# A change to a kernel

A Trainium2 kernel in raw Bass. Each change is traced through the code before it is run; then its result is given, and at the end why.

## The inputs

From the reference program:

~~~python
kernel_name = 'mk_decoder_postln_d1_seqx_r4_299f48'
~~~

The reference program's inputs, by name, type and shape:

~~~text
x: float32 [8, 512, 256]
ctx_1024: float32 [8, 64, 256]
L0_attn_ln_g: float32 [256]
L0_attn_ln_b: float32 [256]
L0_attn_W_in: float32 [1024, 256]
L0_attn_conv_w: float32 [512, 4]
L0_attn_conv_b: float32 [512]
L0_attn_W_x: float32 [48, 512]
L0_attn_W_dt: float32 [512, 16]
L0_attn_dt_bias: float32 [512]
L0_attn_A_log: float32 [512, 16]
L0_attn_D: float32 [512]
L0_attn_W_out: float32 [256, 512]
L0_xattn_Wq: float32 [256, 256]
L0_xattn_Wk: float32 [256, 256]
L0_xattn_Wv: float32 [256, 256]
L0_xattn_gru_wih: float32 [768, 256]
L0_xattn_gru_whh: float32 [768, 256]
L0_xattn_gru_bih: float32 [768]
L0_xattn_gru_bhh: float32 [768]
L0_xattn_slot_norm_w: float32 [256]
L0_xattn_input_norm_w: float32 [256]
L0_ffn_W_fc: float32 [1024, 256]
L0_ffn_W_proj: float32 [256, 1024]
~~~

## The kernel

This version passes the check below. Parts that the changes do not touch are left out, as marked.

~~~python
from contextlib import ExitStack
import concourse.bass as bass
from concourse import mybir
F32 = mybir.dt.float32
BF16 = mybir.dt.bfloat16
ALU = mybir.AluOpType
ACT = mybir.ActivationFunctionType
AX = mybir.AxisListType
P = 128
BATCH, L, E = 8, 512, 256
DIN, NS, DTR, KC = 512, 16, 16, 4
M = 64
F = 4 * E
NI = 3
ET, DT, FT, TT = E // P, DIN // P, F // P, L // P
BC = 2 * NS
PAIRS = NS // 2
GROUPS = DT * PAIRS
LAG = 2
SCALE = float(E) ** -0.5
LN_EPS, RMS_EPS = 1e-5, 1e-6
BETA, THRESHOLD, STEPS = 0.9, 1.0, 5
HR = 3
LN_EXP = "natural_log_exp_and_others"
COLS = {}
_at = 0
for _name, _n in (("conv_w", DT * KC), ("conv_b", DT), ("dt_bias", DT), ("A_log", DT * NS), ("D", DT),
                  ("bih", 6), ("bhh", 6), ("slot_w", ET), ("input_w", ET), ("ln_g", ET), ("ln_b", ET)):
    COLS[_name] = slice(_at, _at + _n)
    _at += _n
NCOLS = _at
COUNTS = """
next_stat next_aggr next_ve next_rs next_norm next_full xnT_ready u_full pre_full upad_zero uacc_ready conv_step uth_ready u_ready
z_full zth_ready sz_ready bc_split dtin_ready sp_abs sp_exp sp_ln dt_ready dtu_ready da_zero yt_ready yback_full
cb_full cb_ready bcb_full da_ready mul_done scan_done hc_done hsum_done ypost_done yz_done
op_half op_full res_done post_stat post_aggr post_ve post_rs post_norm post_full hT_loaded
c_sq c_ve c_rs c_norm x_full pnT_ready g_ready vw_ready sq_ready lnss_done rsb_done sc_done mx_done nmx_done ex_done
rz_done an0_done lnv_done rt_done eps_done newton_done an_done trz_ready nh_ready v1_done v2_done n_ready d_done e_done h_done
xs_done x2_stat x2_aggr x2_ve x2_rs x2_norm x2T_ready
f_full unit_read f_sq fd_full spike x2_kept out_res out_stat out_aggr out_ve out_rs out_norm
xin_load xres_load ctx_load out_store
""".split()
def decoder_layer(nc, x, ctx_in, cols_d, w_inT, w_xT, w_dtT, w_outT, wq_d, wk_d, wv_d, wihT, whhT, w_fcT, w_prT, out):
    with ExitStack() as ctx:
        def sb(name, shape, dt=F32):
            return ctx.enter_context(nc.sbuf_tensor(name, shape, dt))
        def ps(name, shape):
            return ctx.enter_context(nc.psum_tensor(name, shape, F32))
        w_in = sb("w_in", [P, ET, 2 * DIN])
        w_x = sb("w_x", [P, DT, DTR + 3 * BC])
        w_dt = sb("w_dt", [3 * BC + DTR, DIN])[3 * BC:, :]
        w_out = sb("w_out", [P, DT, E])
        whh = sb("whh", [P, ET, 3 * E])
        wvih = sb("wvih", [P, ET, 3 * E])
        mqk = sb("mqk", [P, ET, E])
# ... lines 56 to 83 left out
        sz = sb("sz", [P, DT, L])
        dt = sb("dt", [P, DT, L])
        dtu = sb("dtu", [P, DT, L])
        cb = sb("cb", [P, NS, L])
        bcs = sb("bcs", [3 * BC, L], BF16)
        x1 = sb("x1", [P, TT, E])
        hT = sb("hT", [P, ET, L])
        x2 = sb("x2", [P, TT, E])
        x2_old = sb("x2_old", [P, TT, E])
        x2T = sb("x2T", [P, ET, L])
        xs = sb("xs", [P, 4, 2 * L])
        tr, tz, nh, nn = (xs[:, j, :] for j in range(4))
        y_sb = sb("y_sb", [P, 2 * L])[:]
        reg_m = sb("reg_m", [P, 4 * L])
        mem, acc = reg_m[:, 0:2 * L], reg_m[:, 2 * L:4 * L]
        hid = reg_m[:].rearrange("p (f t) -> p f t", t=L)
        xres = mem.rearrange("p (i e) -> p i e", e=E)
        cnt = sb("cnt", [P, 2 * L], BF16)[:]
        sc = sb("sc", [M, L])
        an = sb("an", [M, L])
        rt = sb("rt", [M, L])
        gT = sb("gT", [P, ET, M])
        pnT = sb("pnT", [P, ET, M])
        vw = sb("vw", [M, 3 * E])
        ctxt = sb("ctxt", [M, E])
        small = sb("small", [M, 8])
        stats = {n: (sb(f"{n}_st", [P, TT, 6]), sb(f"{n}_mv", [P, TT, 2]), sb(f"{n}_var", [P, TT]),
                     sb(f"{n}_rstd", [P, TT])) for n in ("next", "post", "x2", "out")}
        pb = ps("pb", [P, 4, L])
        py = ps("py", [P, L])
        pc = ps("pc", [P, L])
        px = ps("px", [P, 2, L])
        def c_bank(n):
            return py[:] if n in (1, 3) else pc[:]
        def c_reads_before(n):
            return {2: 1, 3: 2, 4: 3}.get(n, n)
        z_banks = (pc[:], py[:], pb[:, 0, :], pb[:, 1, :])
        s = {n: ctx.enter_context(nc.semaphore(n)) for n in COUNTS}
        late_weights_in = ctx.enter_context(nc.semaphore("late_weights_in"))
        weights_in = ctx.enter_context(nc.semaphore("weights_in"))
        consts_done = ctx.enter_context(nc.semaphore("consts_done"))
        params_done = ctx.enter_context(nc.semaphore("params_done"))
        setup_full = ctx.enter_context(nc.semaphore("setup_full"))
        setup_copied = ctx.enter_context(nc.semaphore("setup_copied"))
        a_done = ctx.enter_context(nc.semaphore("a_done"))
        arrived = ctx.enter_context(nc.semaphore("arrived"))
        resumed = ctx.enter_context(nc.semaphore("resumed"))
        go = ctx.enter_context(nc.semaphore("go"))
        def col(name, j):
            return cols[:, COLS[name].start + j:COLS[name].start + j + 1]
        def tokens(dram, b):
            return dram[bass.ds(b, 1)].rearrange("a (i p) e -> (a p) i e", p=P)
        wq, wk, wv = (xs[:, 0:2, :].rearrange("p a (b t) -> p (a b) t", b=2)[:, j, :].rearrange("p (k n) -> p k n", k=ET) for j in range(3))
        wih = xs[:, 2:4, :].rearrange("p a t -> p (a t)")[:, 0:ET * 3 * E].rearrange("p (k n) -> p k n", k=ET)
        def k_rows(w):
            return w.rearrange("(k p) n -> p k n", p=P)
# ... lines 140 to 142 left out
        MERGE_SLOT = 10
        block = ctx.enter_context(nc.Block())
        def meet(eng, nxt):
            eng.drain().then_inc(arrived, 1)
            eng.wait_ge(go, nxt)
            eng.sem_inc(resumed, 1)
        def iterations(eng, body):
            for i in range(3):
                body(i, True, i >= 1, i >= 2, False)
            with eng.Fori(3, BATCH) as i:
                body(i, True, True, True, True)
            for i in range(BATCH, BATCH + 3):
                body(i, False, i == BATCH, i <= BATCH + 1, True)
        SLOTS = GROUPS + LAG + 1
        SPIKE_OPS = 2 + 3 * (STEPS - 1)
        def chunk_end(g):
            c, r = divmod(g - LAG, PAIRS)
            return c - 1 if 1 <= c <= DT and r == 0 else None
        plan = {}
        def place(position, *steps):
            plan.setdefault(position, []).extend(steps)
        def place_round(k, positions):
            parts = ([("sq", k)], [("norm", k)], [("score", k)], [("gate_h", k, 0)], [("soft", k)], [("colsum", k)], [("renorm", k)],
                     [("gate_x", k, 0), ("gate_h", k, 1), ("gate_x", k, 1)], [("gate_h", k, 2), ("gate_x", k, 2)],
                     [("gate_h", k, 3), ("gate_x", k, 3), ("cand_h", k, 0)],
                     [("cand_h", k, 1), ("cand_x", k, 0), ("cand_x", k, 1)], [("cand", k)], [("update", k)])
            for position, part in zip(positions, parts):
                place(position, *part)
        place("start", ("ctx", 0), ("spike", 0), ("ctx_norm",))
        place("z", ("ctx", 1), ("ctx", 2))
        place("u", ("ctx", 3))
        place("x", *(("spike", n) for n in range(1, 3)))
        place("dt", *(("spike", n) for n in range(3, 6)))
        for n in range(6, SPIKE_OPS):
            place(n - 6, ("spike", n))
        UPS = FT // 2
        units = [(half, *unit) for half in range(2) for unit in [("up", f) for f in range(UPS)] + [("down", i2) for i2 in range(TT)]]
        for position, (half, name, j) in zip((10, 11, 12, 13, 18, 19, 19, 20, 21, 22, 23, 24, 29, 30, 31, 32), units):
            place(position, (name, half, j))
        place_round(0, ("u", "x", "dt", "dt", *range(9)))
        place_round(1, (9, 9, 10, 10, *range(11, 20)))
        place_round(2, (20, 20, 21, 21, *range(22, 31)))
        place(1, ("sp_exp",))
        place(2, ("sp_ln",))
        for c in range(1, DT):
            place(2 * c + 1, ("dt", c))
        place(8, ("out_stats",))
        place(9, ("out_norm",))
        place(26, ("keep_x2",))
        place(27, ("next_stats",))
        place(31, ("final", 0))
        place(32, ("final", 1))
        place(33, ("final", 2), ("final", 3))
        SPIKE_STEPS, FFN_STEPS, MAMBA_STEPS = ("spike", "out_stats", "out_norm"), ("up", "down", "keep_x2"), ("next_stats", "sp_exp", "sp_ln", "dt")
        def reads_before(half, name, j):
            return half * (UPS + TT // 2) + (j if name == "up" else UPS + j // 2)
        def reads_before_slot(g):
            return sum(step[0] == "up" or (step[0] == "down" and step[2] % 2 == 1)
                       for position in range(g) for step in plan.get(position, ()))
        def chunks_back(g):
            return sum(chunk_end(position) is not None for position in range(g + 1))
        def take(position, slot_step, mamba, slots, ffn, spikes):
            for step in plan.get(position, ()):
                kind = step[0]
                if (spikes if kind in SPIKE_STEPS else ffn if kind in FFN_STEPS else mamba if kind in MAMBA_STEPS else slots):
                    if kind in ("up", "down"):
                        slot_step(*step, back=chunks_back(position) if mamba else 0, spikes=spikes, mamba=mamba)
                    else:
                        slot_step(*step, spikes=spikes, ffn=ffn)
        @block.sync
        def _(sp_):
            for dst, src in loads:
                sp_.dma_start(dst[:], src).then_inc(weights_in, 16)
            for dst, src in late_loads:
                sp_.dma_start(dst[:], src).then_inc(late_weights_in, 16)
            sp_.wait_ge(weights_in, 16 * len(loads))
            sp_.wait_ge(arrived, 4)
            sp_.sem_clear(range(s[COUNTS[0]].num, s[COUNTS[-1]].num + 1))
            sp_.sem_clear(arrived)
            sp_.sem_inc(go, 1)
            def body(i, mamba, slots, ffn, spikes):
                waits = []
                if mamba:
                    sp_.dma_start(xin[:], tokens(x, (i + 1) % BATCH)).then_inc(s["xin_load"], 16)
                    if slots:
                        sp_.wait_ge(s["pnT_ready"], 2)
                    sp_.dma_start(ctxt[:], ctx_in[bass.ds(i, 1)].rearrange("a m e -> (a m) e")).then_inc(s["ctx_load"], 16)
                    waits += ["xin_load", "ctx_load"]
                if spikes:
                    sp_.wait_ge(s["out_norm"], TT)
                    sp_.dma_start(tokens(out, i - 3), acc.rearrange("p (i e) -> p i e", e=E)).then_inc(s["out_store"], 16)
                    waits += ["out_store"]
                if mamba:
                    if ffn:
                        sp_.wait_ge(s["fd_full"], 2 * TT)
                    sp_.dma_start(xres, tokens(x, i)).then_inc(s["xres_load"], 16)
                    waits += ["xres_load"]
                for w in waits:
                    sp_.wait_ge(s[w], 16)
                sp_.wait_ge(arrived, 4)
                sp_.sem_clear(range(s[COUNTS[0]].num, s[COUNTS[-1]].num + 1))
                sp_.sem_clear(arrived)
                sp_.sem_inc(go, 1)
            iterations(sp_, body)
        @block.gpsimd
        def _(pool):
            pool.memset(ones[:], 1.0).then_inc(consts_done, 1)
            pool.memset(mhalf[:], -0.5).then_inc(consts_done, 1)
            pool.memset(rms_eps[:], RMS_EPS).then_inc(consts_done, 1)
            pool.memset(ident[:], 0.0).then_inc(consts_done, 1)
# ... lines 253 to 255 left out
            def rstd(name):
                pool.wait_ge(s[f"{name}_ve"], 1)
                pool.tensor_tensor(stats[name][3][:], stats[name][2][:], mhalf[:], ALU.pow).then_inc(s[f"{name}_rs"], 1)
            pool.memset(upad[:, :, 0:KC - 1], 0.0).then_inc(s["upad_zero"], 1)
            rstd("next")
            meet(pool, 1)
            def slot_step(step, k=0, j=0, back=0, ffn=False, spikes=False, mamba=False):
                if (step, k) == ("ctx", 0):
                    pool.wait_ge(s["c_ve"], 1)
                    pool.tensor_tensor(small[:, 2:3], small[:, 1:2], mhalf[0:M, 0:1], ALU.pow).then_inc(s["c_rs"], 1)
                elif step == "cand":
                    pool.wait_ge(s["n_ready"], ET * (k + 1))
                    pool.tensor_tensor(nh, hT[:].rearrange("p a t -> p (a t)"), nn, ALU.subtract).then_inc(s["d_done"], 1)
                elif (step, k) == ("final", 1):
                    rstd("x2")
                elif step == "out_stats":
                    rstd("out")
                elif step == "next_stats":
                    rstd("next")
                elif step == "dt":
                    step_size(k)
            def step_size(c):
                pool.wait_ge(s["sp_ln"], c + 1)
                pool.tensor_tensor(dt[:, c], dt[:, c], sp[:, c], ALU.add).then_inc(s["dt_ready"], 1)
                pool.wait_ge(s["dt_ready"], c + 1)
                pool.tensor_tensor(dtu[:, c], dt[:, c], u2[:, c], ALU.mult).then_inc(s["dtu_ready"], 1)
            def body(i, mamba, slots, ffn, spikes):
                def filler(position):
                    take(position, slot_step, mamba, slots, ffn, spikes)
                for position in ("start", "z", "u", "x"):
                    filler(position)
                if mamba:
                    pool.wait_ge(s["conv_step"], (KC - 1) * DT)
                    pool.wait_ge(s["bc_split"], 5)
                    pool.wait_ge(s["pre_full"], DT + 1)
                    pool.memset(d_a[:, :, :, 0:1], 0.0).then_inc(s["da_zero"], 1)
                    step_size(0)
                filler("dt")
                for g in range(SLOTS):
                    if mamba and g < GROUPS:
                        q = g % PAIRS
                        pool.wait_ge(s["scan_done"], g + 1)
                        pool.wait_ge(s["cb_ready"], 2 * q + 2)
                        pool.tensor_tensor(h[:, g % HR], h[:, g % HR], cb[:, 2 * q:2 * q + 2], ALU.mult).then_inc(s["hc_done"], 1)
                    if mamba and chunk_end(g) is not None:
                        c = chunk_end(g)
                        pool.wait_ge(s["ypost_done"], c + 1)
                        pool.tensor_tensor(yv[:, c], yv[:, c], sz[:, c], ALU.mult).then_inc(s["yz_done"], 1)
                    filler(g)
                if mamba:
                    pool.wait_ge(s["scan_done"], GROUPS)
                    pool.memset(upad[:, :, 0:KC - 1], 0.0).then_inc(s["upad_zero"], 1)
                    rstd("post")
                meet(pool, i + 2)
            iterations(pool, body)
        @block.tensor
        def _(pe):
            def merge_weights():
                pe.wait_ge(late_weights_in, 16 * len(late_loads))
                for e1 in range(ET):
                    for d in range(ET):
                        mm = pe.matmul(px[:, e1, 0:E], wk[:, d, e1 * P:(e1 + 1) * P], wq[:, d, :], start=(d == 0), stop=(d == ET - 1))
                mm.then_inc(setup_full, 1)
                for e1 in range(ET):
                    pe.wait_ge(setup_copied, e1 + 1)
                    for j in range(2):
                        for d in range(ET):
                            mm = pe.matmul(px[:, j, 0:384], wv[:, d, e1 * P:(e1 + 1) * P], wih[:, d, j * 384:(j + 1) * 384],
                                           start=(d == 0), stop=(d == ET - 1))
                    mm.then_inc(setup_full, 1)
            def next_transposes():
                pe.wait_ge(s["next_norm"], TT)
                for e in range(ET):
                    for i2 in range(TT):
                        mm = pe.transpose((pc, py)[e][:, i2 * P:(i2 + 1) * P], xn[:, i2, e * P:(e + 1) * P], ident[:])
                    mm.then_inc(s["next_full"], 1)
            def u_proj(c):
                if c == 0:
                    pe.wait_ge(s["xnT_ready"], ET)
                for e in range(ET):
                    mm = pe.matmul(pb[:, c, :], w_in[:, e, c * P:(c + 1) * P], xnT[:, e], start=(e == 0), stop=(e == ET - 1))
                mm.then_inc(s["u_full"], 1)
# ... lines 338 to 342 left out
            meet(pe, 1)
            def slot_step(step, k=0, j=0, back=0, ffn=False, spikes=False, mamba=False):
                if step == "ctx":
                    if k == 1:
# ... lines 347 to 367 left out
                if step == "norm":
                    pe.wait_ge(s["vw_ready"], 2)
                    if k:
                        pe.wait_ge(s["h_done"], k)
                        pe.wait_ge(s["v2_done"], 2 * k)
                    pe.wait_ge(s["sq_ready"], k + 1)
# ... lines 374 to 408 left out
                elif step == "final":
                    if k == 0:
                        pe.wait_ge(s["h_done"], NI)
                        pe.wait_ge(s["v2_done"], 2 * NI)
                        for i2 in range(TT):
                            for e in range(ET):
# ... lines 415 to 423 left out
            def x_proj():
                pe.wait_ge(s["u_ready"], DT)
                for c in range(DT):
                    mm = pe.matmul(pb[0:3 * BC + DTR, 2, :], w_x[:, c], u2[:, c], start=(c == 0), stop=(c == DT - 1))
                mm.then_inc(s["pre_full"], 1)
            def dt_proj():
                pe.wait_ge(s["dtin_ready"], 1)
                for c in range(DT):
                    if c == 2:
                        pe.wait_ge(s["bc_split"], 2)
                    pe.matmul(pb[:, c, :], w_dt[:, c * P:(c + 1) * P], dtin, start=True, stop=True).then_inc(s["pre_full"], 1)
            def z_proj(c):
                for e in range(ET):
                    mm = pe.matmul(z_banks[c], w_in[:, e, (DT + c) * P:(DT + c + 1) * P], xnT[:, e], start=(e == 0), stop=(e == ET - 1))
                mm.then_inc(s["z_full"], 1)
            def out_proj(c):
                for i2 in range(TT):
                    mm = pe.matmul(pb[:, i2, 0:E], yv[:, c, i2 * P:(i2 + 1) * P], w_out[:, c], start=(c == 0), stop=(c == DT - 1))
                    if c == DT - 1:
                        mm.then_inc(s["op_full"], 1)
                if c == 1:
                    mm.then_inc(s["op_half"], 1)
            def unit_start(half, name, j, back):
                if reads_before(half, name, j):
                    pe.wait_ge(s["unit_read"], reads_before(half, name, j))
                if back:
                    pe.wait_ge(s["ypost_done"], back)
            def ffn_up(half, j, back, mamba):
                if mamba and half == 0 and j == 0:
                    pe.wait_ge(s["cb_ready"], NS)
                unit_start(half, "up", j, back)
                f = half * UPS + j
                for e in range(ET):
                    mm = pe.matmul(pc[:], w_fc[:, e, f * P:(f + 1) * P], x2T[:, e], start=(e == 0), stop=(e == ET - 1))
                mm.then_inc(s["f_full"], 1)
            def ffn_down(half, i2, back):
                unit_start(half, "down", i2, back)
                pe.wait_ge(s["f_sq"], UPS * (half + 1))
                for j in range(UPS):
                    mm = pe.matmul(pc[:, (i2 % 2) * E:(i2 % 2 + 1) * E], hid[:, j, i2 * P:(i2 + 1) * P], w_pr[:, half * UPS + j],
                                   start=(j == 0), stop=(j == UPS - 1))
                mm.then_inc(s["fd_full"], 1)
            def bcb(g):
                n = 2 * (g % PAIRS)
                if g < 2:
                    pe.wait_ge(s["sp_abs"], 2 * g + 2)
                    pe.wait_ge(s["bc_split"], 5)
                else:
                    pe.wait_ge(s["scan_done"], g - 1)
                for j in range(2):
                    mm = pe.matmul(pb[:, 2 * (g % 2) + j, :], sel[:, n + j:n + j + 1].to_broadcast([3 * BC, P]), bcs[:], start=True, stop=True)
                mm.then_inc(s["bcb_full"], 1)
            def cbm(n):
                if n < 2:
                    pe.wait_ge(s["sz_ready"], DT)
                else:
                    pe.wait_ge(s["cb_ready"], c_reads_before(n))
                pe.matmul(c_bank(n), sel[:, NS + n:NS + n + 1].to_broadcast([3 * BC, P]), bcs[:], start=True, stop=True).then_inc(s["cb_full"], 1)
            def hsum(g):
                c, q = g // PAIRS, g % PAIRS
                pe.wait_ge(s["hc_done"], g + 1)
                if q == 0 and c:
                    pe.wait_ge(s["yt_ready"], c)
                for j in range(2):
                    for i2 in range(TT):
                        cols_ = slice(i2 * P, (i2 + 1) * P)
                        mm = pe.matmul(py[:, cols_], h[:, g % HR, j, cols_], ident[:], is_transpose=True,
                                       start=(q == 0 and j == 0 and i2 == 0), stop=(q == PAIRS - 1 and j == 1), skip_group_check=True)
                mm.then_inc(s["hsum_done"], 1)
            def y_back(c, reads):
                if reads:
                    pe.wait_ge(s["unit_read"], reads)
                pe.wait_ge(s["yt_ready"], c + 1)
                for i2 in range(TT):
                    mm = pe.transpose(pc[:, i2 * P:(i2 + 1) * P], yv[:, c, i2 * P:(i2 + 1) * P], ident[:])
                mm.then_inc(s["yback_full"], 1)
            def body(i, mamba, slots, ffn, spikes):
                def filler(position):
                    take(position, slot_step, mamba, slots, ffn, spikes)
                filler("start")
                if mamba:
                    for c in range(DT):
                        z_proj(c)
                filler("z")
                filler("u")
                if mamba:
                    x_proj()
                filler("x")
                if mamba:
                    pe.wait_ge(s["sz_ready"], DT)
                    dt_proj()
                filler("dt")
                for g in range(SLOTS):
                    if mamba:
                        if g == 0:
                            bcb(0)
                        if g + 1 < GROUPS:
                            bcb(g + 1)
                        if g == 0:
                            cbm(0)
                            cbm(1)
                        if g + 1 < PAIRS:
                            cbm(2 * g + 2)
                        if chunk_end(g) is not None:
                            y_back(chunk_end(g), reads_before_slot(g) if ffn else 0)
                        if LAG <= g < GROUPS + LAG:
                            hsum(g - LAG)
                        if g + 1 < PAIRS:
                            cbm(2 * g + 3)
                        if g == MERGE_SLOT and not slots:
                            merge_weights()
                    filler(g)
                if mamba:
                    pe.wait_ge(s["scan_done"], GROUPS)
                    pe.wait_ge(s["yz_done"], DT - 1)
                    for c in range(DT - 1):
                        out_proj(c)
                    pe.wait_ge(s["yz_done"], DT)
                    out_proj(DT - 1)
                if mamba:
                    next_transposes()
                    pe.wait_ge(s["res_done"], TT)
                    u_proj(0)
                    u_proj(1)
                    pe.wait_ge(s["post_norm"], TT)
                    if slots:
                        pe.wait_ge(s["x2T_ready"], ET)
                    for e in range(ET):
                        for i2 in range(TT):
                            mm = pe.transpose(px[:, e, i2 * P:(i2 + 1) * P], x1[:, i2, e * P:(e + 1) * P], ident[:])
                        mm.then_inc(s["post_full"], 1)
                    u_proj(2)
                    u_proj(3)
                meet(pe, i + 2)
            iterations(pe, body)
        @block.scalar
        def _(act):
            def merge_weights():
                act.wait_ge(setup_full, 1)
                act.activation(mqk[:], px[:, :, 0:E], ACT.Copy).then_inc(setup_copied, 1)
                for e1 in range(ET):
                    act.wait_ge(setup_full, 2 + e1)
                    act.activation(wvih[:, e1, :].rearrange("p (j n) -> p j n", n=384), px[:, :, 0:384], ACT.Copy).then_inc(setup_copied, 1)
            act.wait_ge(weights_in, 16 * len(loads))
            act.activation(neg_a[:], cols[:, COLS["A_log"]], ACT.Exp).then_inc(a_done, 1)
            def next_copies():
                for e in range(ET):
                    act.wait_ge(s["next_full"], e + 1)
                    act.activation(xnT[:, e], (pc, py)[e][:], ACT.Identity, scale=col("ln_g", e), bias=col("ln_b", e)).then_inc(s["xnT_ready"], 1)
            def u_copies(j):
                act.wait_ge(s["u_full"], j + 1)
                act.activation(upad[:, j, KC - 1:], pb[:, j, :], ACT.Copy)
                act.activation(u2[:, j], pb[:, j, :], ACT.Identity, scale=col("conv_w", j * KC + KC - 1),
                               bias=col("conv_b", j)).then_inc(s["uacc_ready"], 1)
# ... lines 578 to 581 left out
            meet(act, 1)
            def slot_step(step, k=0, j=0, back=0, ffn=False, spikes=False, mamba=False):
                if step == "ctx":
                    if k == 0:
                        act.activation(sc[:, 0:E], ctxt[:], ACT.Square, accum_out=small[:, 0:1]).then_inc(s["c_sq"], 1)
# ... lines 587 to 600 left out
                if step == "sq":
                    if k:
                        act.wait_ge(s["h_done"], k)
                    act.activation(nn, hT[:].rearrange("p a t -> p (a t)"), ACT.Square).then_inc(s["sq_ready"], 1)
                elif step == "norm":
# ... lines 606 to 627 left out
                elif step == "up":
                    if spikes and k == 0 and j == 0:
                        act.wait_ge(s["out_norm"], TT)
                    if spikes and k == 0 and j == 2:
                        act.wait_ge(s["out_store"], 16)
                    act.wait_ge(s["f_full"], UPS * k + j + 1)
                    act.activation(hid[:, j], pc[:], ACT.Relu).then_inc(s["unit_read"], 1)
                    act.wait_ge(s["unit_read"], reads_before(k, "up", j) + 1)
                    act.activation(hid[:, j], hid[:, j], ACT.Square).then_inc(s["f_sq"], 1)
                elif step == "down" and k == 0 and j % 2:
                    act.wait_ge(s["fd_full"], j + 1)
                    act.activation(y_sb[:, (j // 2) * L:(j // 2 + 1) * L], pc[:], ACT.Copy).then_inc(s["unit_read"], 1)
                elif step == "keep_x2":
                    if spikes:
                        act.wait_ge(s["out_res"], 1)
                    act.activation(x2_old[:], x2[:], ACT.Copy).then_inc(s["x2_kept"], 1)
                elif step == "sp_exp":
                    act.activation(sp[:, 1:], sp[:, 1:], ACT.Exp, scale=-1.0).then_inc(s["sp_exp"], 1)
                elif step == "sp_ln":
                    act.wait_ge(s["sp_exp"], 2)
                    for c in range(1, DT):
                        act.activation(sp[:, c], sp[:, c], ACT.Ln, bias=1.0).then_inc(s["sp_ln"], 1)
                elif step == "cand":
                    for j in range(ET):
# ... lines 652 to 654 left out
                elif step == "final" and k == 3:
                    for e in range(ET):
                        act.wait_ge(s["x_full"], 4 + 10 * NI + 2 + e)
                        act.activation(x2T[:, e], px[:, e, :], ACT.Copy).then_inc(s["x2T_ready"], 1)
            def body(i, mamba, slots, ffn, spikes):
                def filler(position):
                    take(position, slot_step, mamba, slots, ffn, spikes)
                filler("start")
                def u_tanh(j):
                    act.wait_ge(s["conv_step"], 6 * (j // 2) + 5 + j % 2)
                    act.activation(dtu[:, j], u2[:, j], ACT.Tanh, scale=0.5).then_inc(s["uth_ready"], 1)
                def z_tanh(j):
                    act.wait_ge(s["z_full"], j + 1)
                    act.activation(sz[:, j], z_banks[j], ACT.Tanh, scale=0.5).then_inc(s["zth_ready"], 1)
                def softplus_parts(c):
                    act.wait_ge(s["pre_full"], 2 + c)
                    act.activation(dt[:, c], pb[:, c, :], ACT.Relu, bias=col("dt_bias", c))
                    act.activation(sp[:, c], pb[:, c, :], ACT.Abs, bias=col("dt_bias", c)).then_inc(s["sp_abs"], 1)
# ... lines 673 to 686 left out
                if mamba:
                    act.wait_ge(s["pre_full"], 1)
                    act.activation(dtin, pb[3 * BC:3 * BC + DTR, 2, :], ACT.Copy).then_inc(s["dtin_ready"], 1)
                filler("x")
                if mamba:
                    softplus_parts(0)
                    act.wait_ge(s["sp_abs"], 1)
                    act.activation(sp[:, 0], sp[:, 0], ACT.Exp, scale=-1.0).then_inc(s["sp_exp"], 1)
                    act.wait_ge(s["sp_exp"], 1)
                    act.activation(sp[:, 0], sp[:, 0], ACT.Ln, bias=1.0).then_inc(s["sp_ln"], 1)
                    for c in range(1, DT):
                        softplus_parts(c)
                filler("dt")
                def cb_copy(n):
                    act.wait_ge(s["cb_full"], n + 1)
                    act.activation(cb[:, n], c_bank(n), ACT.Copy).then_inc(s["cb_ready"], 1)
                def decay(g):
                    c, n = g // PAIRS, 2 * (g % PAIRS)
                    if g == 0:
                        act.wait_ge(s["da_zero"], 1)
                    if g % PAIRS == 0:
                        act.wait_ge(s["dt_ready"], c + 1)
                    if g >= 2:
                        act.wait_ge(s["scan_done"], g - 1)
                    for j in range(2):
                        ins = act.activation(d_a[:, g % 2, j, 1:], dt[:, c, 1:], ACT.Exp, scale=neg_a[:, c * NS + n + j:c * NS + n + j + 1])
                    ins.then_inc(s["da_ready"], 1)
                for g in range(SLOTS):
                    if mamba:
# ... lines 716 to 718 left out
                            cb_copy(1)
                        if g + 1 < PAIRS:
                            cb_copy(2 * g + 2)
                        if g + 1 < GROUPS:
                            decay(g + 1)
                        if g + 1 < PAIRS:
                            cb_copy(2 * g + 3)
                        if g > LAG and (g - LAG) % PAIRS == PAIRS - 1:
                            c = (g - LAG) // PAIRS
                            act.wait_ge(s["hsum_done"], PAIRS * (c + 1))
                            act.wait_ge(s["dt_ready"], DT)
                            act.activation(yv[:, c], py[:], ACT.Copy).then_inc(s["yt_ready"], 1)
                        if g == MERGE_SLOT and not slots:
                            merge_weights()
                    filler(g)
                if mamba:
                    next_copies()
                    act.wait_ge(s["upad_zero"], 1)
                    u_copies(0)
                    u_copies(1)
                    if slots:
                        act.wait_ge(s["x_full"], 4 + 10 * NI + 1)
                    for e in range(ET):
                        act.wait_ge(s["post_full"], e + 1)
                        act.activation(hT[:, e], px[:, e, :], ACT.Copy).then_inc(s["hT_loaded"], 1)
                    u_copies(2)
                    u_copies(3)
                meet(act, i + 2)
            iterations(act, body)
        @block.vector
        def _(dve):
            dve.wait_ge(weights_in, 16 * len(loads))
            dve.wait_ge(a_done, 1)
            dve.wait_ge(consts_done, 5)
            dve.tensor_scalar(neg_a[:], neg_a[:], -1.0, None, ALU.mult)
            dve.tensor_tensor(half_b[:], cols[:, COLS["bih"]], cols[:, COLS["bhh"]], ALU.add).then_inc(params_done, 1)
            dve.wait_ge(params_done, 1)
            dve.tensor_copy(half_b[:, 4:6], cols[:, COLS["bhh"].start + 4:COLS["bhh"].start + 6]).then_inc(params_done, 1)
            dve.wait_ge(params_done, 2)
            dve.tensor_scalar(half_b[:], half_b[:], 0.5, None, ALU.mult)
            dve.tensor_scalar(half_d[:], cols[:, COLS["D"]], 0.5, None, ALU.mult)
            dve.tensor_scalar(g_scale[:], cols[:, COLS["slot_w"]], SCALE, None, ALU.mult)
            dve.tensor_scalar(w_x[:, :, 3 * BC:], w_x[:, :, 3 * BC:], 0.5, None, ALU.mult)
            for r in range(3):
                o = r * BC
                dve.tensor_scalar(w_x[:, :, o:o + NS], w_x[:, :, o:o + NS], 0.25, None, ALU.mult)
                dve.tensor_scalar(w_x[:, :, o + NS:o + BC], w_x[:, :, o + NS:o + BC], 0.5, None, ALU.mult)
            dve.tensor_tensor(sel32[:], ident[0:3 * BC, 0:BC], ident[0:3 * BC, BC:2 * BC], ALU.add).then_inc(params_done, 1)
            dve.wait_ge(params_done, 3)
# ... lines 768 to 770 left out
            def norm_stats(name, src):
                st, mv, var, _ = stats[name]
                for i2 in range(TT):
                    dve.bn_stats(st[:, i2], src[:, i2]).then_inc(s[f"{name}_stat"], 1)
                dve.wait_ge(s[f"{name}_stat"], TT)
                for i2 in range(TT):
                    dve.bn_aggr(mv[:, i2], st[:, i2]).then_inc(s[f"{name}_aggr"], 1)
                dve.wait_ge(s[f"{name}_aggr"], TT)
                dve.tensor_scalar(var[:], mv[:, :, 1], LN_EPS, None, ALU.add).then_inc(s[f"{name}_ve"], 1)
            def norm_apply(name, src, dst):
                _, mv, _, rstd = stats[name]
                dve.wait_ge(s[f"{name}_rs"], 1)
                for i2 in range(TT):
                    dve.tensor_scalar(dst[:, i2], src[:, i2], mv[:, i2, 0:1], rstd[:, i2:i2 + 1], ALU.subtract,
                                      ALU.mult).then_inc(s[f"{name}_norm"], 1)
            norm_stats("next", xin)
            norm_apply("next", xin, xn)
            meet(dve, 1)
            def slot_step(step, k=0, j=0, back=0, ffn=False, spikes=False, mamba=False):
                if step == "spike":
                    spike(k)
                elif step == "out_stats":
                    dve.wait_ge(s["out_res"], 1)
                    norm_stats("out", memv)
                elif step == "out_norm":
                    norm_apply("out", memv, accv)
                elif step == "ctx_norm":
                    dve.wait_ge(s["c_rs"], 1)
                    dve.tensor_scalar(ctxt[:], ctxt[:], small[:, 2:3], None, ALU.mult).then_inc(s["c_norm"], 1)
                elif step == "down" and k == 1 and j % 2:
                    half = y_sb[:, (j // 2) * L:(j // 2 + 1) * L]
                    dve.wait_ge(s["unit_read"], reads_before(k, step, j))
                    dve.wait_ge(s["fd_full"], TT + j + 1)
                    dve.tensor_tensor(half, half, pc[:], ALU.add).then_inc(s["unit_read"], 1)
                elif step == "next_stats":
                    dve.wait_ge(s["xin_load"], 16)
                    norm_stats("next", xin)
                if step == "ctx":
                    if k == 0:
                        dve.wait_ge(s["c_sq"], 1)
# ... lines 811 to 813 left out
                if step == "score":
# ... lines 815 to 818 left out
                    dve.wait_ge(s["mx_done"], k + 1)
                    dve.tensor_scalar(small[:, 4:5], small[:, 3:4], -1.0, None, ALU.mult).then_inc(s["nmx_done"], 1)
                elif step == "soft":
                    dve.wait_ge(s["ex_done"], k + 1)
                    dve.reciprocal(small[:, 6:7], small[:, 5:6]).then_inc(s["rz_done"], 1)
                    dve.wait_ge(s["rz_done"], k + 1)
                    dve.tensor_scalar(an[:], sc[:], small[:, 6:7], None, ALU.mult).then_inc(s["an0_done"], 1)
                elif step == "renorm":
                    dve.wait_ge(s["rt_done"], k + 1)
# ... lines 828 to 832 left out
                elif step == "cand":
                    dve.wait_ge(s["nh_ready"], ET * (k + 1))
                    dve.scalar_tensor_tensor(nh, tr, 1.0, nh, ALU.add, ALU.mult).then_inc(s["v1_done"], 1)
                    dve.wait_ge(s["v1_done"], k + 1)
                    for j2 in range(ET):
# ... lines 838 to 840 left out
                elif step == "update":
                    dve.wait_ge(s["d_done"], k + 1)
                    dve.scalar_tensor_tensor(nh, tz, 1.0, nh, ALU.add, ALU.mult).then_inc(s["e_done"], 1)
                    dve.wait_ge(s["e_done"], k + 1)
                    dve.scalar_tensor_tensor(hT[:].rearrange("p a t -> p (a t)"), nh, 0.5, nn, ALU.mult, ALU.add).then_inc(s["h_done"], 1)
                elif step == "final":
                    x2v = x2[:].rearrange("p i e -> p (i e)")
                    if k == 0:
                        if ffn:
                            dve.wait_ge(s["x2_kept"], 1)
                        dve.wait_ge(s["x_full"], 4 + 10 * NI + 1)
                        dve.tensor_tensor(x2v, px[:].rearrange("p a t -> p (a t)"), x1[:].rearrange("p i e -> p (i e)"),
                                          ALU.add).then_inc(s["xs_done"], 1)
                        dve.wait_ge(s["xs_done"], 1)
                        norm_stats("x2", x2)
                    if k == 1:
                        norm_apply("x2", x2, x2)
            def spike(n):
                if n == 0:
                    dve.tensor_scalar(cnt, y_sb, THRESHOLD, None, ALU.is_gt).then_inc(s["spike"], 1)
                    return
                dve.wait_ge(s["spike"], n)
                if n == SPIKE_OPS - 1:
                    dve.scalar_tensor_tensor(mem, cnt, 1.0 / STEPS, x2_old[:].rearrange("p i e -> p (i e)"), ALU.mult,
                                             ALU.add).then_inc(s["out_res"], 1)
                    return
                t, k = divmod(n - 1, 3)
                old = mem if t else y_sb
                if k == 0:
                    ins = dve.scalar_tensor_tensor(acc, old, BETA, y_sb, ALU.mult, ALU.add)
                if k == 1:
                    ins = dve.scalar_tensor_tensor(mem, old, THRESHOLD, acc, ALU.is_gt, ALU.subtract, reverse1=True)
                if k == 2:
                    ins = dve.scalar_tensor_tensor(cnt, mem, THRESHOLD, cnt, ALU.is_gt, ALU.add)
                ins.then_inc(s["spike"], 1)
            memv = mem.rearrange("p (i e) -> p i e", e=E)
            accv = acc.rearrange("p (i e) -> p i e", e=E)
            def body(i, mamba, slots, ffn, spikes):
                def filler(position):
                    take(position, slot_step, mamba, slots, ffn, spikes)
                def gate(c):
                    dve.wait_ge(s["zth_ready"], c + 1)
                    dve.scalar_tensor_tensor(sz[:, c], sz[:, c], 1.0, z_banks[c], ALU.add, ALU.mult).then_inc(s["sz_ready"], 1)
                filler("start")
                if mamba:
                    for c0 in (0, 2):
                        for t in range(KC - 1):
                            for c in (c0, c0 + 1):
                                if t:
                                    dve.wait_ge(s["conv_step"], 3 * c0 + 2 * t + c - c0 - 1)
                                dve.scalar_tensor_tensor(u2[:, c], upad[:, c, t:t + L], col("conv_w", c * KC + t), u2[:, c],
                                                         ALU.mult, ALU.add).then_inc(s["conv_step"], 1)
                filler("z")
                if mamba:
                    for c in range(DT):
                        dve.wait_ge(s["uth_ready"], c + 1)
                        dve.scalar_tensor_tensor(u2[:, c], dtu[:, c], 1.0, u2[:, c], ALU.add, ALU.mult).then_inc(s["u_ready"], 1)
                    for c in range(DT):
                        gate(c)
                filler("x")
                if mamba:
                    dve.wait_ge(s["pre_full"], 1)
# ... lines 903 to 909 left out
                    dve.tensor_tensor(bcs[2 * BC:3 * BC], bcr[2 * BC:3 * BC], bcs[2 * BC:3 * BC], ALU.subtract).then_inc(s["bc_split"], 1)
                filler("dt")
                def mul(g):
                    c, b = g // PAIRS, 2 * (g % 2)
                    dve.wait_ge(s["bcb_full"], g + 1)
                    if g % PAIRS == 0:
                        dve.wait_ge(s["dtu_ready"], c + 1)
                    dve.tensor_tensor(pb[:, b:b + 2, :], pb[:, b:b + 2, :], dtu[:, c:c + 1, :].to_broadcast([P, 2, L]),
                                      ALU.mult).then_inc(s["mul_done"], 1)
                def scan(g):
                    b = 2 * (g % 2)
                    dve.wait_ge(s["da_ready"], g + 1)
                    dve.wait_ge(s["mul_done"], g + 1)
                    if g >= HR:
                        dve.wait_ge(s["hsum_done"], g - HR + 1)
                    dve.tensor_tensor_scan(h2[:, g % HR], d_a2[:, g % 2], pb[:, b:b + 2, :].rearrange("p a t -> p (a t)"), 0.0,
                                           ALU.mult, ALU.add).then_inc(s["scan_done"], 1)
                for g in range(SLOTS):
                    if mamba:
                        if g == 0:
                            mul(0)
                        if g < GROUPS:
                            scan(g)
                        if g + 1 < GROUPS:
                            mul(g + 1)
                        if chunk_end(g) is not None:
                            c = chunk_end(g)
                            dve.wait_ge(s["yback_full"], c + 1)
                            dve.scalar_tensor_tensor(yv[:, c], u2[:, c], half_d[:, c:c + 1], pc[:], ALU.mult, ALU.add).then_inc(s["ypost_done"], 1)
                        if g == MERGE_SLOT and not slots:
                            dve.wait_ge(late_weights_in, 16 * len(late_loads))
                            dve.tensor_scalar(w_out[:], w_out[:], 0.5, None, ALU.mult)
                    filler(g)
                if mamba:
                    dve.wait_ge(s["op_half"], 1)
                    norm_apply("next", xin, xn)
                    dve.wait_ge(s["xres_load"], 16)
                    for i2 in range(TT):
                        dve.wait_ge(s["op_full"], i2 + 1)
                        dve.scalar_tensor_tensor(xres[:, i2], xres[:, i2], 2.0, pb[:, i2, 0:E], ALU.mult, ALU.add).then_inc(s["res_done"], 1)
                    dve.wait_ge(s["res_done"], TT)
                    norm_stats("post", xres)
                    norm_apply("post", xres, x1)
                meet(dve, i + 2)
            iterations(dve, body)
def kernel(**inputs):
    import numpy as np
    import concourse.bacc as bacc
    from concourse.bass_utils import run_bass_kernel_spmd
    def rows(a, n):
        a = np.asarray(a).reshape(n, P, -1)
        return a.transpose(1, 0, 2).reshape(P, -1)
    w = {k: np.asarray(v) for k, v in inputs.items()}
    w_x = w["L0_attn_W_x"].T
    cols = np.concatenate([rows(w["L0_attn_conv_w"], DT), rows(w["L0_attn_conv_b"], DT), rows(w["L0_attn_dt_bias"], DT),
                           rows(w["L0_attn_A_log"], DT), rows(w["L0_attn_D"], DT), rows(w["L0_xattn_gru_bih"], 6),
                           rows(w["L0_xattn_gru_bhh"], 6), rows(w["L0_xattn_slot_norm_w"], ET),
                           rows(w["L0_xattn_input_norm_w"], ET), rows(w["L0_attn_ln_g"], ET), rows(w["L0_attn_ln_b"], ET)], axis=1)
# ... lines 968 to 978 left out
    args = [nc.dram_tensor(k, a.shape, F32, kind="ExternalInput").ap() for k, a in arrays.items()]
    out = nc.dram_tensor("x_out", (BATCH, L, E), F32, kind="ExternalOutput").ap()
# ... lines 981 to 984 left out
~~~

## The check

Each version is built for the chip and then run in the instruction-level simulator with its race detector on. The run must end, and the outputs must be finite and agree with the reference within bounds. A version can fail by a data race, a semaphore race, a deadlock, NaN or inf, wrong values, a read of memory that it has not written, or a refusal by the build. The simulator fills memory that was never written with NaN and refuses most reads of bytes that still belong to an earlier tile. The race detector takes semaphore waits and drains, with what follows from them, as order. Queue order serves between TensorE's matmuls and transposes, except in the row-tile case below; on another engine it does not order a compute instruction's write after an earlier compute instruction's read, whatever the distance. It also counts as data races, when nothing orders them, two engines on one PSUM bank and 32-partition quadrant, reads included; two matmuls from different row tiles of one tiling mode into one bank and quadrant; and two Pool instructions in which different Q7 cores both read or both write the same 16 partitions, the cores being counted from each operand's start partition. A wait on an engine's compute instruction covers its earlier compute instructions. Most reads of SBUF or PSUM bytes last written under another tensor's name are refused, padding included.

## Change 1, to the kernel above

~~~diff
--- before.py
+++ after.py
@@ -97,7 +97,7 @@
         reg_m = sb("reg_m", [P, 4 * L])
         mem, acc = reg_m[:, 0:2 * L], reg_m[:, 2 * L:4 * L]
         hid = reg_m[:].rearrange("p (f t) -> p f t", t=L)
-        xres = mem.rearrange("p (i e) -> p i e", e=E)
+        xres = tr.rearrange("p (i e) -> p i e", e=E)
         cnt = sb("cnt", [P, 2 * L], BF16)[:]
         sc = sb("sc", [M, L])
         an = sb("an", [M, L])
@@ -158,6 +158,7 @@
         def chunk_end(g):
             c, r = divmod(g - LAG, PAIRS)
             return c - 1 if 1 <= c <= DT and r == 0 else None
+        EARLY_SPIKES = 6
         plan = {}
         def place(position, *steps):
             plan.setdefault(position, []).extend(steps)
@@ -168,13 +169,11 @@
                      [("cand_h", k, 1), ("cand_x", k, 0), ("cand_x", k, 1)], [("cand", k)], [("update", k)])
             for position, part in zip(positions, parts):
                 place(position, *part)
-        place("start", ("ctx", 0), ("spike", 0), ("ctx_norm",))
+        place("start", ("ctx", 0), ("ctx_norm",))
         place("z", ("ctx", 1), ("ctx", 2))
         place("u", ("ctx", 3))
-        place("x", *(("spike", n) for n in range(1, 3)))
-        place("dt", *(("spike", n) for n in range(3, 6)))
-        for n in range(6, SPIKE_OPS):
-            place(n - 6, ("spike", n))
+        for position, n in zip((33, 33, "end", "end", "end", "post", "x", "x", "dt", "dt", "dt", 0, 1, 2), range(SPIKE_OPS)):
+            place(position, ("early_spike" if n < EARLY_SPIKES else "spike", n))
         UPS = FT // 2
         units = [(half, *unit) for half in range(2) for unit in [("up", f) for f in range(UPS)] + [("down", i2) for i2 in range(TT)]]
         for position, (half, name, j) in zip((10, 11, 12, 13, 18, 19, 19, 20, 21, 22, 23, 24, 29, 30, 31, 32), units):
@@ -186,14 +185,14 @@
         place(2, ("sp_ln",))
         for c in range(1, DT):
             place(2 * c + 1, ("dt", c))
-        place(8, ("out_stats",))
-        place(9, ("out_norm",))
+        place(4, ("out_stats",))
+        place(5, ("out_norm",))
         place(26, ("keep_x2",))
         place(27, ("next_stats",))
         place(31, ("final", 0))
         place(32, ("final", 1))
-        place(33, ("final", 2), ("final", 3))
-        SPIKE_STEPS, FFN_STEPS, MAMBA_STEPS = ("spike", "out_stats", "out_norm"), ("up", "down", "keep_x2"), ("next_stats", "sp_exp", "sp_ln", "dt")
+        place("end", ("final", 2), ("final", 3))
+        SPIKE_STEPS, FFN_STEPS, MAMBA_STEPS = ("spike", "out_stats", "out_norm"), ("up", "down", "keep_x2", "early_spike"), ("next_stats", "sp_exp", "sp_ln", "dt")
         def reads_before(half, name, j):
             return half * (UPS + TT // 2) + (j if name == "up" else UPS + j // 2)
         def reads_before_slot(g):
@@ -233,8 +232,10 @@
                     sp_.dma_start(tokens(out, i - 3), acc.rearrange("p (i e) -> p i e", e=E)).then_inc(s["out_store"], 16)
                     waits += ["out_store"]
                 if mamba:
-                    if ffn:
-                        sp_.wait_ge(s["fd_full"], 2 * TT)
+                    if slots:
+                        sp_.wait_ge(s["h_done"], NI)
+                    else:
+                        sp_.wait_ge(s["scan_done"], GROUPS)
                     sp_.dma_start(xres, tokens(x, i)).then_inc(s["xres_load"], 16)
                     waits += ["xres_load"]
                 for w in waits:
@@ -538,6 +539,8 @@
                     pe.wait_ge(s["yz_done"], DT - 1)
                     for c in range(DT - 1):
                         out_proj(c)
+                filler("end")
+                if mamba:
                     pe.wait_ge(s["yz_done"], DT)
                     out_proj(DT - 1)
                 if mamba:
@@ -731,6 +734,7 @@
                         if g == MERGE_SLOT and not slots:
                             merge_weights()
                     filler(g)
+                filler("end")
                 if mamba:
                     next_copies()
                     act.wait_ge(s["upad_zero"], 1)
@@ -787,7 +791,7 @@
             norm_apply("next", xin, xn)
             meet(dve, 1)
             def slot_step(step, k=0, j=0, back=0, ffn=False, spikes=False, mamba=False):
-                if step == "spike":
+                if step in ("spike", "early_spike"):
                     spike(k)
                 elif step == "out_stats":
                     dve.wait_ge(s["out_res"], 1)
@@ -857,9 +861,11 @@
                         norm_apply("x2", x2, x2)
             def spike(n):
                 if n == 0:
+                    dve.wait_ge(s["unit_read"], 2 * (UPS + TT // 2))
                     dve.tensor_scalar(cnt, y_sb, THRESHOLD, None, ALU.is_gt).then_inc(s["spike"], 1)
                     return
-                dve.wait_ge(s["spike"], n)
+                if n != EARLY_SPIKES:
+                    dve.wait_ge(s["spike"], n if n < EARLY_SPIKES else n - EARLY_SPIKES)
                 if n == SPIKE_OPS - 1:
                     dve.scalar_tensor_tensor(mem, cnt, 1.0 / STEPS, x2_old[:].rearrange("p i e -> p (i e)"), ALU.mult,
                                              ALU.add).then_inc(s["out_res"], 1)
@@ -940,6 +946,7 @@
                             dve.wait_ge(late_weights_in, 16 * len(late_loads))
                             dve.tensor_scalar(w_out[:], w_out[:], 0.5, None, ALU.mult)
                     filler(g)
+                filler("end")
                 if mamba:
                     dve.wait_ge(s["op_half"], 1)
                     norm_apply("next", xin, xn)
@@ -949,6 +956,8 @@
                         dve.scalar_tensor_tensor(xres[:, i2], xres[:, i2], 2.0, pb[:, i2, 0:E], ALU.mult, ALU.add).then_inc(s["res_done"], 1)
                     dve.wait_ge(s["res_done"], TT)
                     norm_stats("post", xres)
+                filler("post")
+                if mamba:
                     norm_apply("post", xres, x1)
                 meet(dve, i + 2)
             iterations(dve, body)
~~~

### Trace

1. Hunks in order.
- a. `xres` moves from `mem` (`reg_m[:, 0:1024]`) to `tr` (`xs[:, 0, :]`), same shape.
- b. `EARLY_SPIKES = 6`.
- c. Spike placement: n=0,1 at slot 33; n=2,3,4 at "end"; n=5 at "post" (kind `early_spike`); n=6,7 at "x"; n=8,9,10 at "dt"; n=11,12,13 at slots 0,1,2.
- d. `out_stats` to slot 4, `out_norm` to slot 5; `final` 2 and 3 to "end"; `early_spike` is gated by `ffn`.
- e. The wait before the `xres` load becomes `h_done >= 3` (slots) or `scan_done >= 32`.
- f. TensorE: `filler("end")` between `out_proj(2)` and `out_proj(3)`; touches `px`, `x_full`.
- g. ScalarE: `filler("end")` before `next_copies`; touches `x2T`, `px`.
- h. VectorE `slot_step` accepts `early_spike`.
- i. `spike(0)` waits `unit_read >= 12`; the `spike` waits are renumbered.
- j. VectorE: `filler("end")` and `filler("post")`; touch `cnt`, `mem`, `acc`.

2. Constants and trips. SPIKE_OPS = 2 + 3·4 = 14, and the tuple has 14 positions. UPS = 4, TT = 4, GROUPS = 32, SLOTS = 35. Trip flags (mamba, slots, ffn, spikes): i=0 (1,0,0,0); i=1 (1,1,0,0); i=2 (1,1,1,0); i=3..7 all set; i=8 (0,1,1,1); i=9 (0,0,1,1); i=10 (0,0,0,1). Early spikes run in i=2..9 and late spikes in i=3..10, so each batch gets n=0..5 in one trip and n=6..13 in the next. Parts of `body`, `kernel` and `slot_step` are left out and are not used here.

3. Does the `spike` semaphore still order the chain? It is cleared once per trip. Within a full trip the late spikes come first in program order. n=6 has no wait and raises the count to 1; n=7 waits 1, and so on up to n=12, which raises it to 7; n=13 waits 7 and increments `out_res` instead. So the count stands at 7 when slot 33 is reached in trips 3..9. Then n=0 raises it to 8, n=1 waits `spike >= 1`, n=2 waits 2, n=3 waits 3, n=4 waits 4, n=5 waits 5. All five thresholds are below 7 and are met by the late spikes' increments. In trip 2, with no late spikes, the count starts at 0 and the waits are exact. In the passing code the chain ran 0..13 within one trip and every wait was exact.

4. Are those waits ambiguous in the sense of a semaphore race? Every `spike` increment comes from VectorE. In trip 3, n=13 has already waited for count 7 on the same queue, so increments 1..7 are ordered before the early waits. The wait of n=1 is always met by n=6's increment. The waits are stale, with a fixed source, and they order nothing new.

5. What do the early spikes then access in trip 3?
- n=1 (t=0, k=0): `scalar_tensor_tensor(acc, old, BETA, y_sb, ...)` with `old = y_sb` writes `acc`.
- n=2 (k=1), at "end": writes `mem`, reads `acc`.
- n=3 (k=2): reads `mem` and `cnt`, writes `cnt`, directly behind n=2.
- n=4 (t=1, k=0): reads `mem`, writes `acc`, which n=2 read.

Is there another wait that covers them? Between n=1 and n=2 lies slot 34: `chunk_end(34)` gives divmod(32, 8) = (4, 0), so c = 3, and VectorE waits `yback_full >= 4`. TensorE's `y_back(3)` waits `unit_read >= reads_before_slot(34) = 12` and `yt_ready >= 4`. The twelfth `unit_read` is VectorE's add at slot 32, which precedes n=0 and n=1, so it does not cover n=1. `yt_ready` follows `hsum_done` 32, `hc_done` 32 and `scan_done` 32, the scan at slot 31. Nothing covers n=1.

Between n=2, n=3 and n=4 there is no instruction at all: VectorE's `slot_step` has nothing printed for `final` 2 or 3, and in the "end" list the spikes are placed first. The Trainium skill, "VectorE: DVE Perf Modes", states that the pipeline drain does not make a same-engine read-after-write safe without a semaphore. n=3 reads `mem` written by n=2 with only a stale wait, and n=4 overwrites `acc` after n=2's read, which queue order does not cover under the check's rule. This is a data race, present from trip 3 on whatever the timing.

6. Trip 2, which comes earlier: are the early writes of `mem` and `acc` ordered after `hid`'s readers? `hid` spans all of `reg_m`. `spike(0)` waits `unit_read >= 12`; the count is 4 + 2 + 4 + 2 = 12. The last increment follows `fd_full >= TT + 3 + 1 = 8`, the last `ffn_down` matmul, which also followed `f_sq >= 8`. So `hid` is finished, and `y_sb` is complete. In later trips the `out` store from `acc` is covered through ScalarE's `out_store` wait at up (0, 2), which precedes those `unit_read` increments. This closes.

7. `xres` in `tr`, trip 0. `wq`, `wk` and `wv` alias `xs[:, 0:2]`; `wq` and `wk` are exactly `tr`. `merge_weights` reads them on TensorE at slot 10, after `late_weights_in`. The load waits `scan_done >= 32`; scan 31 follows `mul(31)`, which waits `bcb_full >= 32`, a TensorE matmul at slot 30 that is later than slot 10. The matmul order carries the merge reads, so the load is ordered.

8. `xres` in `tr`, trips with slots. `h_done >= 3` is the `update` of round 2 at slot 30. It follows `cand` on VectorE, the printed reader of `tr`, through the waits `v1_done` and `e_done`. The writer of `tr` is left out; VectorE's `cand` reads its result after `nh_ready`. The next write of `tr` by its left-out writer is after `meet`, which drains. All views share the name `xs`. Nothing is found on the printed lines.

9. `final` 2 and 3 at "end". TensorE still waits `x2T_ready >= ET` before the `post` transposes into `px`, and ScalarE issues those copies before `next_copies`. ScalarE's copies wait `x_full`, raised by TensorE after `out_proj(2)`, which needs `yz_done >= 3`; that does not depend on ScalarE's later work. No cycle appears. `x2T` is read by `ffn_up` only in the next trip.

10. Late spikes in trip 3. n=6 reads `mem` and `cnt` from trip 2, separated by `meet`; with `xres` moved, nothing overwrites `mem` in between. n=13 reads `x2_old`, written at slot 26 of the previous trip. ScalarE's first `hid` write at slot 10 still waits `out_norm >= TT`, now raised at slot 5. Pool's `rstd("out")` moves with the plan. The values stay those of the original sequence if executed in order.

11. Weighing. Trips 0 to 2 show no fault on the printed lines. In trip 3 the early chain n=1..4 loses its ordering because the count already stands at 7. A semaphore race is less likely, since step 4 shows the meeting increments are fixed and ordered. The forecast is a data race on `acc` or `mem` between consecutive VectorE spike instructions, first at n=2 reading `acc`.

Verdict before the run: it fails with a data race (chance of passing: 4 in 100).

### Result

The version failed with a data race.

~~~text
RaceCondition: Single-core race (core 0)
READ(reg_m) without proper synchronization with prior op WRITE(reg_m) which is DVE instruction #698, but this READ is only synchronized with DVE instructions through #692.
Prior Instruction I-6785 : DVE TensorScalarPtr wait:S[spike]>=1 out=[dt.float32@reg_m_set+1024:[[2048, 128], [1, 1024]]] in=[dt.float32@y_sb_set:[[1024, 128], [1, 1024]], 0.9, dt.float32@y_sb_set:[[1024, 128], [1, 1024]]] op0=AluOpType.mult reverse0=False op1=AluOpType.add reverse1=False apply_transpose=False is_tensor_scalar_addr=False is_scalar_tensor_tensor=True is_tensor_tensor_scan=False negate_second_output=False  update:S[spike]++1
Current Instruction I-6789 : DVE TensorScalarPtr wait:S[spike]>=2 out=[dt.float32@reg_m_set:[[2048, 128], [1, 1024]]] in=[dt.float32@y_sb_set:[[1024, 128], [1, 1024]], 1, dt.float32@reg_m_set+1024:[[2048, 128], [1, 1024]]] op0=AluOpType.is_gt reverse0=False op1=AluOpType.subtract reverse1=True apply_transpose=False is_tensor_scalar_addr=False is_scalar_tensor_tensor=True is_tensor_tensor_scan=False negate_second_output=False  update:S[spike]++1
~~~

## Trying a fix

Steps 3 to 5 found this. I-6785, waiting `spike` >= 1, is n=1 writing `acc` (`reg_m`+1024); I-6789, waiting >= 2, is n=2 reading it. Seven late increments satisfy that wait, so it does not bring synchronization to #698. Early waits need those seven added when `spikes` is set.

~~~diff
--- before.py
+++ after.py
@@ -793,5 +793,5 @@
             def slot_step(step, k=0, j=0, back=0, ffn=False, spikes=False, mamba=False):
                 if step in ("spike", "early_spike"):
-                    spike(k)
+                    spike(k, spikes)
                 elif step == "out_stats":
                     dve.wait_ge(s["out_res"], 1)
@@ -860,5 +860,5 @@
                     if k == 1:
                         norm_apply("x2", x2, x2)
-            def spike(n):
+            def spike(n, late):
                 if n == 0:
                     dve.wait_ge(s["unit_read"], 2 * (UPS + TT // 2))
@@ -866,5 +866,5 @@
                     return
                 if n != EARLY_SPIKES:
-                    dve.wait_ge(s["spike"], n if n < EARLY_SPIKES else n - EARLY_SPIKES)
+                    dve.wait_ge(s["spike"], n + (SPIKE_OPS - 1 - EARLY_SPIKES if late else 0) if n < EARLY_SPIKES else n - EARLY_SPIKES)
                 if n == SPIKE_OPS - 1:
                     dve.scalar_tensor_tensor(mem, cnt, 1.0 / STEPS, x2_old[:].rearrange("p i e -> p (i e)"), ALU.mult,
~~~

With `spikes` set, n=0 raises the count from 7 to 8 and n=1 to n=5 wait for 8 to 12, each exactly met by its predecessor. In trip 2 they wait for 1 to 5. Late waits keep their fresh count. This orders every chain access without a deadlock. The remaining risk is a fault in the relocated `xres` or in the left-out `final` lines, neither of which shows on printed code. Chance of passing: 87 in 100.

The patched version passed the check.

The run confirms that the shifted thresholds pass the check with the `xres` move and the "end" and "post" placements kept; the patched version was not run on a chip. The patch cures the fault: with `spikes` set the early waits become 8 to 12, and without it they stay 1 to 5. Nothing of the change is given up. The patch computes the seven from `SPIKE_OPS` and `EARLY_SPIKES`; it holds only while all the late spikes of a trip come before its n=0.

## Why change 1 failed

By the checker's rule a VectorE read must be ordered behind an earlier VectorE write by a wait that covers it or an explicit drain; queue order alone does not serve. Before the change n=0 to n=13 ran in one trip on a count that started at 0, so each wait was exact.

The Trainium skill, "VectorE: DVE Perf Modes", calls a same-engine read-after-write unsafe without a semaphore, but says one intervening VectorE op removes it. The `ypost_done` op sits between n=1 and n=2 in trips 3 to 7, though not in 8 and 9, nor between n=2 and n=3. Its measured cases are scalars and tail reads, so chip harm here is unsettled (not run).

The trace in hindsight. Steps 3 and 5 decided it, and they hold; step 11 named the reported access.

The message settles step 4: the stale waits were reported as a data race. The further pairs of step 5 (n=3 reading `mem`, n=4 overwriting `acc`) share the cause, and the patched version orders them through the shifted thresholds. That version keeps the `xres` move and the "end" placement, and the run found no fault in either. Step 8 rested on the left-out writer of `tr`, and step 9 on left-out `x_full` increments.

To carry over. When a semaphore-ordered chain is split across loop trips and both halves count on one semaphore cleared once per trip, recount its value at each wait in a trip that runs both halves. A threshold already met by the other half's increments, all issued before its own half starts, orders nothing within its own half.
